# Two-layer graph network with layer normalisation and residuals over 1250 nodes

A Trainium2 kernel in raw Bass, and a series of changes to it. Each change is traced through the code, then its result is given.

Every engine walks the same list `STEPS` and acts on the steps it knows, so the list fixes the order of work in each engine's program. The tensor engine forms matrix products and transposes in PSUM groups numbered by `accs`. It uses six rotating banks, and `take` waits on `bank_free` before a bank is used again. ScalarE copies the high half of a result and VectorE subtracts it to get the low half; `acc_ready`, `hi_ready` and `bank_free` carry the order between the three engines. SBUF places are fixed by offset and shared by buffers of different phases, so loads from SP and the cuts of weights wait until the earlier owner of the bytes has been read.

## The inputs

The reference program's inputs, by name, type and shape:

~~~text
x: float32 [1250, 1024]
src: int32 [20000]
dst: int32 [20000]
edge_weight: float32 [20000]
L0_gnn_wenc: float32 [500, 1024]
L0_gnn_benc: float32 [500]
L0_gnn_wdec: float32 [1024, 500]
L0_gnn_bdec: float32 [1024]
L0_gnn_conv_weight: float32 [500, 500]
L0_gnn_lin_weight: float32 [500, 500]
L1_gnn_W: float32 [1024, 1024]
L1_gnn_b: float32 [1024]
~~~

## The kernel

This version passes the check below. Parts that the changes do not touch are left out, as marked.

~~~python
from contextlib import ExitStack
import concourse.bass as bass
from concourse import mybir
ALU = mybir.AluOpType
ACT = mybir.ActivationFunctionType
AX = mybir.AxisListType.X
F32 = mybir.dt.float32
F32R = mybir.dt.float32r
F16 = mybir.dt.float16
BF16 = mybir.dt.bfloat16
I32 = mybir.dt.int32
U32 = mybir.dt.uint32
NODES, D, F, EDGES = 1250, 1024, 500, 20000
P = 125
T = NODES // P
KD = D // 128
KF = F // P
W = 25
NW = NODES // W
WC = W * T
WT = P // W
B = 2 * P
NB = NODES // B
BW = B // W
ALIGN = 32
SLOTS = 4
ROW = SLOTS * 128
CH = EDGES // P
RING = 8
UNITS = 13
STG = 4
XBANKS = 6
AFTER = 3
LATE = 3
ZRING = 9
HSCALE = 1024.0
MAGIC = 12582912.0
EPS = 1e-5
KEY, SLO, WHI, WLO = range(4)
def schedule():
    def norms(b):
        return [("stats", 2 * b), ("stats", 2 * b + 1), ("norm", 2 * b), ("norm", 2 * b + 1)]
    steps = norms(0) + [("edges",), ("hot", 0)]
    dense = [("t", 0, q) for q in range(KD // 2)] + norms(1)
    for b in range(1, NB):
        dense += [("t", b, q) for q in range(KD // 2)]
        if b == 1:
            dense += norms(2) + [("cut", "we", k) for k in range(KD)] + norms(3) + norms(4)
        dense += [("e", b - 1, f) for f in range(KF)]
    dense += [("e", NB - 1, f) for f in range(KF)]
    dense += [("load", "wl")]
    dense += [("cut", "wc", k) for k in range(KF)]
    dense += [("g", t) for t in range(T - AFTER)]
    cost = {"stats": 1.2, "norm": 0.4, "cut": 0.6, "t": 0.8, "e": 2.5, "g": 3.0, "load": 0.0}
    total, spent, w = sum(cost[s[0]] for s in dense), 0.0, 0
    for s in dense + [("end",)]:
        while w < NW and (w * total <= spent * NW or s[0] == "end"):
            steps += [("hot", w + 1)] * (w + 1 < NW) + [("win", w)]
            w += 1
        if s[0] != "end":
            steps += [s]
            spent += cost[s[0]]
    steps += [("general",)]
    steps += [("raw", 0)]
    for i in range(AFTER):
        steps += [("cut", "wl", k) for k in range(KF) if k % AFTER == i]
        steps += [("g", T - AFTER + i)]
    for n in range(NB):
        if n:
            steps += [("raw", n)]
        steps += [("unit", n, k) for k in range(T)] + [("s", n)]
        if n == 0:
            steps += [("degrees",)]
    steps += [("counts", 0)]
    steps += [("cut", "wd", k) for k in range(KF)]
    steps += [("c", 0, q) for q in range(3)]
    for t in range(T):
        steps += [("p", t), ("stats1", t)]
        counts = [("counts", t + 1)] + [("c", t + 1, q) for q in range(3)] if t + 1 < T - LATE else []
        steps += counts[:2] + [("norm1", t)] + counts[2:]
        steps += [("h1lo", t)]
    steps += [("load", "w1")]
    for t in range(T - LATE, T):
        steps += [("counts", t)] + [("c", t, q) for q in range(3)]
    steps += [("flag",), ("bias",)]
    for b in range(NB):
        for k in range(1 if b else 0, KD):
            if b == 0 and k >= KD // 2:
                steps += [("cut", "w1", k - KD // 2)]
            steps += [("z", b, k)]
        if b == 0:
            steps += [("cut", "w1", k) for k in range(KD // 2, KD)]
        if b + 1 < NB:
            steps += [("z", b + 1, 0)]
        steps += [("o", 2 * b + j) for j in range(2)]
    return steps
def build(nc, x, rows_src, rows_dst, rows_w, nat_src, nat_dst, nat_w,
          wenc, benc, wdec, bdec, wconv, wlin, w1, b1, out):
    adj = nc.dram_tensor("adj_scratch", (P, NW, 2 * WC), F32).ap()
    x1d = nc.dram_tensor("x1_scratch", (NODES, D), F32).ap()
# ... lines 101 to 103 left out
    STEPS = schedule()
    banks_of = {}
    accs, his, n_bank = {}, {}, 0
    for s in STEPS:
        if s[0] in "tegspczo" or s[0] in ("bias",):
            names = {"s": [(*s, f) for f in range(KF)] if s[0] == "s" else None,
                     "p": [(*s, i) for i in range(2)], "o": [(*s, i) for i in range(2)]}.get(s[0]) or [s]
# ... lines 111 to 116 left out
    with ExitStack() as ctx:
        base = (nc.sbuf_base + 31) // 32 * 32
        def at(name, shape, dt, off):
            assert base + off <= nc.sbuf_usable_end
            return nc.alloc_sbuf_tensor_at(name, shape, dt, offset=base + off)
        def sem(name):
            return ctx.enter_context(nc.semaphore(name))
        top = [0]
        def small(name, shape, dt):
            n = 1
            for s in shape[1:]:
                n *= s
            off = top[0]
            top[0] += (n * (2 if dt in (F16, BF16) else 4) + 31) // 32 * 32
            return at(name, shape, dt, off)
# ... lines 132 to 163 left out
        CST = 20480
        assert top[0] <= CST, top[0]
        R1, R2, R3, R4, R5, R6, R7 = CST, 61440, 93440, 125440, 165440, 181440, 201920
        KEEP = 209920
        h0 = at("h0", [P, T, D], F32, R1)
        we = [at(f"we{i}", [128, KD, F], F32R, R2 + 16000 * i) for i in range(2)]
        h0T = [[at(f"h0T{b}{i}", [128, KD, B], F32R, R3 + 16000 * b + 8000 * i) for i in range(2)] for b in range(2)]
        hT = [at(f"hT{i}", [P, KF, NODES], F32R, R4 + 20000 * i) for i in range(2)]
        wc = [at(f"wc{i}", [P, KF, F], F32R, R5 + 8000 * i) for i in range(2)]
        sig = at("sig", [P, 2, B], F32, KEEP)
        ei = [at(f"ei{i}", [NW, ROW], I32, R4 + 2048 * i) for i in range(2)]
# ... lines 175 to 181 left out
        below = at("below", [NW // 10, 10, NW], F32, R4 + 2048 * 11 + 10016)
        hist = at("hist", [NW // 10, 10], F32, R4 + 2048 * 11 + 12032)
        o_key = at("o_key", [128, RING, WC], F32R, R6)
        o_src = [at(f"o_src{i}", [128, RING, 128], F32R, R6 + RING * WC * 4 + RING * 512 * i) for i in range(3)]
        stage = at("stage", [P, STG, 2 * WC], F32, R7)
        gen_i = [at(f"gen_i{i}", [P, CH], I32, R3 + 640 * i) for i in range(2)]
        gen = [at(f"gen{i}", [P, CH], F32, R3 + 640 * (2 + i)) for i in range(9)]
        g_ = [at(f"g{i}", [P, T, F], F32R, R1 + 20000 * i) for i in range(2)]
        wl = [at(f"wl{i}", [P, KF, F], F32R, R2 + 8000 * i) for i in range(2)]
        st = [at("st_hi", [P, KF, NODES], F32R, R2 + 16000), at("st_lo", [P, KF, NODES], F32R, R5)]
        oU = R2 + 16000 + 20000
        units = [at(f"unit{i}", [P, UNITS, B], F32R, oU + (UNITS * B * 4 + 31) // 32 * 32 * i) for i in range(2)]
        raw = at("raw", [P, 2, BW, W, T], F32, R5 + 20000)
        a2 = [at("a2_hi", [P, T, NODES], F16, R1), at("a2_lo", [P, T, NODES], F16, R5 - 25024)]
        x1 = at("x1", [P, 2, D], F32, R1 + 25024)
        craw = [at("craw0", [P, WT, W, T], F32, R1 + 25024 + 8192), at("craw1", [P, WT, W, T], F32, R5 + 20000 + 20480)]
        wd = [at("wd_hi", [P, KF, D], F32R, oU), at("wd_lo", [P, KF, D], F32R, R1 + 40320)]
        hr = at("hr", [P, D], F32, oU + 16384)
        h1 = [at("h1_hi", [P, T, D], F16, R5 - 25024 - 20480), at("h1_lo", [P, T, D], F16, R5 + 20000)]
        oW = R1 + 25024
        w1s = [at("w1_hi", [128, KD, D], F32R, oW), at("w1_lo", [128, KD, D], F32R, oW + 32768)]
        xo = at("xo", [P, 2, D], F32, oW + 65536)
        z = [at(f"z{i}", [128, ZRING, B], F32R, R5 + (4 * B * ZRING + 31) // 32 * 32 * i) for i in range(2)]
        bt = at("bt", [P, D], F32, R5 + 20000 + 20480)
        cut_of = {
            "we": (at("we_raw", [128, KD, F], F32, R2 + 16000), we),
            "wc": (at("wc_raw", [P, KF, F], F32, R5 + 8000), wc),
            "wl": (at("wl_raw", [P, KF, F], F32, R2 + 8000), wl),
            "wd": (at("wd_raw", [P, KF, D], F32, R1 + 40320), wd),
            "w1": (at("w1_raw", [128, KD, D], F32, oW + 32768), w1s),
        }
        assert oW + 65536 + 8192 <= R5 - 25024 - 20480 and R1 + 25024 + 8192 + 5024 <= R1 + 40320
        bank = [ctx.enter_context(nc.psum_tensor(f"bank{i}", [128, 512], F32)) for i in range(8)]
        wbank = bank[XBANKS:]
        GEN_STEPS = 7
# ... lines 217 to 219 left out
        x_in = [sem(f"x_in{t}") for t in range(T)]
        cut_in = {n: sem(f"{n}_in") for n in ("we", "wc", "wl", "wd", "w1_first", "w1_second")}
        raw_in = [sem(f"raw_in{i}") for i in range(2)]
        craw_in = [sem(f"craw_in{i}") for i in range(2)]
# ... lines 224 to 279 left out
        def acc_done(eng, g):
            eng.wait_ge(acc_ready, accs[g] + 1)
        def hi_done(eng, g):
            eng.wait_ge(hi_ready, his[g] + 1)
        def read_done(eng, g):
            eng.wait_ge(bank_free, accs[g] + 1)
        def cut_done(eng, name, k):
            eng.wait_ge(cut_ready, cuts["cut", name, k] + 1)
        def loaded(eng, name, k):
            if name == "w1":
                name = "w1_first" if k < KD // 2 else "w1_second"
            eng.wait_ge(cut_in[name], 16)
        def z_free(eng, b, k):
            i = b * KD + k - ZRING
            if i >= 0:
                acc_done(eng, ("o", 2 * (i // KD) + 1, 1))
        def unit_free(eng, u):
            n, k = divmod(u, T)
            if k == T - 1:
                acc_done(eng, ("s", n, KF - 1))
            else:
                eng.wait_ge(unit_used, n * (T - 1) + k + 1)
        @block.sync
        def _(sp):
# ... lines 304 to 312 left out
            def load_raw(n):
                if n >= 2:
                    sp.wait_ge(unit_ready, T * (n - 1))
                sp.dma_start(raw[:, n % 2, :, :, :].rearrange("p w d s -> p w (d s)"),
                             adj[:, BW * n:BW * (n + 1), WC:2 * WC]).then_inc(raw_in[n % 2], 16)
            def load_x(t):
                if t >= 2:
                    sp.wait_ge(x1_out[t % 2], 16 * (t // 2))
                    sp.wait_ge(relu_ready, T + t - 1)
                sp.dma_start(x1[:, t % 2, :], x_t[:, t, :]).then_inc(xb_in[t % 2], 16)
            def load_counts(k):
                if k >= 2:
                    acc_done(sp, ("c", k - 2, 2))
                sp.dma_start(craw[k % 2][:].rearrange("p w d s -> p w (d s)"),
                             adj[:, WT * k:WT * (k + 1), 0:WC]).then_inc(craw_in[k % 2], 16)
            for s in STEPS:
                if s[0] == "win":
# ... lines 330 to 332 left out
                elif s[0] == "general":
# ... lines 334 to 336 left out
                    m = sp.value_load(missed[0:1, 0:1], min_val=0, max_val=1)
                    with sp.If(m != 0):
                        acc_done(sp, ("e", NB - 1, KF - 1))
                        for i, a in enumerate((nat_src, nat_dst)):
# ... lines 341 to 345 left out
                elif s == ("load", "wl"):
                    acc_done(sp, ("e", NB - 1, KF - 1))
                    sp.dma_start(cut_of["wl"][0][:], wlin.rearrange("(k p) f -> p k f", p=P)).then_inc(cut_in["wl"], 16)
                elif s == ("load", "w1"):
                    acc_done(sp, ("p", T - 1, 1))
                    for h, name in enumerate(("w1_first", "w1_second")):
                        ks = slice(KD // 2 * h, KD // 2 * (h + 1))
                        sp.dma_start(cut_of["w1"][0][:, ks, :],
                                     w1.rearrange("(k p) f -> p k f", p=128)[:, ks, :]).then_inc(cut_in[name], 16)
                elif s[0] == "raw":
                    if s[1] == 0:
                        load_raw(0)
                    if s[1] + 1 < NB:
                        load_raw(s[1] + 1)
                elif s[0] == "s" and s[1] == NB - 1:
                    sp.wait_ge(unit_used, (NB - 1) * (T - 1) + 1)
                    sp.dma_start(cut_of["wd"][0][:], wdec.rearrange("(k p) f -> p k f", p=P)).then_inc(cut_in["wd"], 16)
                    acc_done(sp, ("s", NB - 1, KF - 1))
                    load_counts(0)
                    load_counts(1)
                    load_x(0)
                    load_x(1)
                elif s[0] == "norm1":
                    t = s[1]
                    read_done(sp, ("p", t, 1))
                    sp.dma_start(x1_t[:, t, :], x1[:, t % 2, :]).then_inc(x1_out[t % 2], 16)
                    if t + 2 < T:
                        load_x(t + 2)
                elif s[0] == "c" and s[2] == 2 and s[1] + 2 < T:
                    load_counts(s[1] + 2)
                elif s[0] == "o":
                    t = s[1]
                    if t == 0:
                        for i in range(2):
                            sp.wait_ge(x1_out[i], 16 * (T // 2))
                        sp.wait_ge(h1_ready, T)
                    if t >= 2:
                        sp.wait_ge(out_done[t % 2], 16 * (t // 2))
                    sp.dma_start(xo[:, t % 2, :], x1_t[:, t, :]).then_inc(xo_in[t % 2], 16)
                    if t >= 1:
                        read_done(sp, ("o", t - 1, 1))
                        sp.dma_start(out_t[:, t - 1, :], xo[:, (t - 1) % 2, :]).then_inc(out_done[(t - 1) % 2], 16)
            read_done(sp, ("o", T - 1, 1))
            sp.dma_start(out_t[:, T - 1, :], xo[:, (T - 1) % 2, :]).then_inc(out_done[(T - 1) % 2], 16)
            for i in range(2):
                sp.wait_ge(out_done[i], 16 * (T // 2))
        @block.gpsimd
        def _(pool):
            def iota(o, pattern, first, step):
                nc.gpsimd.iota(o, pattern, base=first, channel_multiplier=step,
                               allow_small_or_imprecise_dtypes=True).then_inc(iotas, 1)
            iota(lane[:], [[1, 128]], 0, 0)
            iota(pcol[:], [[0, 1]], 0, 1)
# ... lines 399 to 445 left out
        def _(act):
            for s in STEPS:
# ... lines 448 to 452 left out
                elif s[0] in ("stats", "stats1"):
                    t = s[1]
                    act.wait_ge(iotas, 9)
                    act.wait_ge(mv_ready, T * (s[0] == "stats1") + t + 1)
                    nc.scalar.activation(std[:, t:t + 1], mv[:, t, 1:2], ACT.Sqrt, bias=epsc[:]).then_inc(std_ready, 1)
                elif s[0] == "degrees":
                    act.wait_ge(deg_sums, 1)
                    nc.scalar.activation(dsq[:], deg[:], ACT.Sqrt).then_inc(dsq_ready, 1)
                elif s[0] == "cut":
                    raw_w, parts = cut_of[s[1]]
                    loaded(act, s[1], s[2])
                    if s[1:] == ("w1", 0):
                        acc_done(act, ("c", T - 1, 2))
                        for i in range(2):
                            act.wait_ge(x1_out[i], 16 * (T // 2))
                        act.wait_ge(h1_ready, T)
                    if s[1:] == ("wd", 0):
                        acc_done(act, ("s", NB - 1, KF - 1))
                    nc.scalar.copy(parts[0][:, s[2], :], raw_w[:, s[2], :]).then_inc(cut_hi, 1)
                elif s[0] == "t":
                    b, q = s[1:]
# ... lines 474 to 478 left out
                elif s[0] == "e":
# ... lines 480 to 489 left out
                    nc.scalar.activation(hT[0][:, f, B * b:B * (b + 1)], ps, ACT.Sigmoid,
                                         bias=benc_c[:, f:f + 1]).then_inc(hi_ready, 1)
                elif s[0] == "g":
                    t = s[1]
# ... lines 494 to 544 left out
                elif s[0] == "norm1":
                    t = s[1]
                    act.wait_ge(rstd_ready, T + t + 1)
                    if t >= 1:
                        act.wait_ge(h1_ready, t)
                    nc.scalar.activation(hr[:], x1[:, t % 2, :], ACT.Relu, bias=nbias[:, t:t + 1],
                                         scale=rstd[:, t:t + 1])
                    nc.scalar.activation(h1[0][:, t, :], x1[:, t % 2, :], ACT.Relu, bias=nbias[:, t:t + 1],
                                         scale=rstd[:, t:t + 1]).then_inc(relu_ready, 1)
                elif s[0] == "c":
                    k, q = s[1:]
                    c0, c1 = 4 * P * q, min(4 * P * (q + 1), NODES)
                    acc_done(act, s)
                    nc.scalar.copy(a2[0][:, k, c0:c1], bank[banks_of[s]][0:P, 0:c1 - c0]).then_inc(hi_ready, 1)
                elif s[0] == "z":
                    b, k = s[1:]
                    acc_done(act, s)
                    z_free(act, b, k)
                    nc.scalar.copy(z[0][:, (b * KD + k) % ZRING, :], bank[banks_of[s]][:, 0:B]).then_inc(hi_ready, 1)
                elif s[0] == "o":
                    t = s[1]
# ... lines 566 to 570 left out
        def _(dve):
            chain = [0]
            v = nc.vector
            def link(ins):
                chain[0] += 1
                ins.then_inc(vec, 1)
                dve.wait_ge(vec, chain[0])
            def divide(o, tmp, a, n):
                link(v.tensor_scalar(tmp, a, 1.0 / n, -(n - 1) / (2.0 * n), ALU.mult, ALU.add))
                link(v.tensor_scalar(o, tmp, MAGIC, MAGIC, ALU.add, ALU.subtract))
            def statistics(t, src):
                for i in range(2):
                    ins = v.bn_stats(stats[:, t % 2, i, :], src[:, 512 * i:512 * (i + 1)])
                link(ins)
                v.bn_aggr(mv[:, t, :], stats[:, t % 2, :, :].rearrange("p a b -> p (a b)")).then_inc(mv_ready, 1)
            def norm(t, scaled):
                dve.wait_ge(mv_ready, T * scaled + t + 1)
                dve.wait_ge(std_ready, T * scaled + t + 1)
                r, m = rstd[:, t:t + 1], nbias[:, t:t + 1]
                link(v.reciprocal(r, std[:, t:t + 1]))
                if scaled:
                    link(v.tensor_tensor(r, r, dis_s[:, t:t + 1], ALU.mult))
                v.scalar_tensor_tensor(m, mv[:, t, 0:1], -1.0, r, ALU.mult, ALU.mult).then_inc(rstd_ready, 1)
# ... lines 594 to 611 left out
            for s in STEPS:
# ... lines 613 to 682 left out
                        def glink(ins):
                            n[0] += 1
                            ins.then_inc(gen_fields, 1)
                            dve.wait_ge(gen_fields, n[0])
# ... lines 687 to 718 left out
                        hi_done(dve, g)
                        v.tensor_tensor(st[1][:, f, B * n:B * (n + 1)], bank[banks_of[g]][0:P, 0:B],
                                        st[0][:, f, B * n:B * (n + 1)].bitcast(F32), ALU.subtract).then_inc(bank_free, 1)
                elif s[0] == "degrees":
                    dve.wait_ge(deg_ready, 1)
                    link(v.tensor_reduce(deg[:], dacc[:].rearrange("p (d s) -> p s d", s=T), AX, ALU.add))
                    v.tensor_scalar(deg[:], deg[:], 1.0, None, ALU.add).then_inc(deg_sums, 1)
                    dve.wait_ge(dsq_ready, 1)
                    link(v.reciprocal(dis[:], dsq[:]))
                    v.tensor_scalar(dis_u[:], dis[:], 1.0 / HSCALE, None, ALU.mult)
                    link(v.tensor_scalar(dis_s[:], dis[:], HSCALE, None, ALU.mult))
                    link(v.tensor_copy(dis16[:, :, 0], dis_s[:]))
                    v.tensor_tensor(dis16[:, :, 1], dis_s[:], dis16[:, :, 0], ALU.subtract).then_inc(dis_ready, 1)
                    link(v.tensor_reduce(degmax[:], deg[:], AX, ALU.max))
                    v.tensor_scalar(degmax[:], degmax[:], 2048.0, None, ALU.is_gt).then_inc(deg_large, 1)
                    dve.wait_ge(flag_acc, 1)
                    v.tensor_scalar(flag[:], bank[6][0:1, 0:1], 0.0, None, ALU.is_gt).then_inc(flag_ready, 1)
                    dve.wait_ge(dis_ready, 1)
                elif s[0] == "p":
                    t = s[1]
                    dve.wait_ge(xb_ready, t + 1)
                    for i in range(2):
                        g = ("p", t, i)
                        acc_done(dve, g)
                        ins = v.tensor_tensor(x1[:, t % 2, 512 * i:512 * (i + 1)], bank[banks_of[g]][0:P, :],
                                              x1[:, t % 2, 512 * i:512 * (i + 1)], ALU.add).then_inc(bank_free, 1)
                elif s[0] == "stats1":
                    read_done(dve, ("p", s[1], 1))
                    statistics(s[1], x1[:, s[1] % 2, :])
                elif s[0] == "norm1":
                    norm(s[1], 1)
                elif s[0] == "h1lo":
                    t = s[1]
                    dve.wait_ge(relu_ready, T + t + 1)
                    v.tensor_tensor(h1[1][:, t, :], hr[:], h1[0][:, t, :], ALU.subtract).then_inc(h1_ready, 1)
                elif s[0] == "c":
                    k, q = s[1:]
                    c0, c1 = 4 * P * q, min(4 * P * (q + 1), NODES)
                    hi_done(dve, s)
                    v.tensor_tensor(a2[1][:, k, c0:c1], bank[banks_of[s]][0:P, 0:c1 - c0], a2[0][:, k, c0:c1],
                                    ALU.subtract).then_inc(bank_free, 1)
                elif s[0] == "bias":
                    acc_done(dve, s)
                    pc = bank[banks_of[s]][0:P, 0:2 * T].rearrange("p (t i) -> p t i", i=2)
                    v.tensor_reduce(csum[:], pc, AX, ALU.add).then_inc(bank_free, 1)
                    read_done(dve, s)
                    v.tensor_tensor(cb[:], csum[:], dis_u[:], ALU.mult).then_inc(cb_ready, 1)
                elif s[0] == "z":
                    b, k = s[1:]
                    hi_done(dve, s)
                    slot = (b * KD + k) % ZRING
                    v.tensor_tensor(z[1][:, slot, :], bank[banks_of[s]][:, 0:B], z[0][:, slot, :].bitcast(F32),
                                    ALU.subtract).then_inc(bank_free, 1)
                elif s[0] == "o":
# ... lines 773 to 775 left out
                        g = ("o", t, i)
                        acc_done(dve, g)
                        xs = xo[:, t % 2, 512 * i:512 * (i + 1)]
                        v.scalar_tensor_tensor(xs, bank[banks_of[g]][0:P, :], dis_u[:, t:t + 1], xs, ALU.mult,
                                               ALU.add).then_inc(bank_free, 1)
        @block.tensor
        def _(pe):
            def take(g):
                if accs[g] >= XBANKS:
                    pe.wait_ge(bank_free, accs[g] - XBANKS + 1)
                return bank[banks_of[g]]
            def product(o, lhs, rhs, first, last):
                pe.matmul(o, lhs[0], rhs[0], start=first, stop=False, skip_group_check=True)
                pe.matmul(o, lhs[0], rhs[1], start=False, stop=False, skip_group_check=True)
                return pe.matmul(o, lhs[1], rhs[0], start=False, stop=last, skip_group_check=True)
            pe.wait_ge(onehots_nat, 1)
            for c in range(CH):
                ins = pe.matmul(bank[0][0:NW // 10, 0:10], nat_a[:, c, :], nat_b[:, c, :], start=(c == 0), stop=(c == CH - 1))
            ins.then_inc(hist_ready, 1)
            pe.wait_ge(hist_copied, 1)
            for c in range(10):
                ins = pe.matmul(bank[1][0:NW, 0:1], below[:, c, :], hist[:, c:c + 1], start=(c == 0), stop=(c == 9))
            ins.then_inc(starts_acc, 1)
            for s in STEPS:
                if s[0] == "edges":
                    pe.wait_ge(fields_ready, 1)
                    for i in range(4):
                        for j in range(SLOTS):
                            c = ((i % 2) * SLOTS + j) * NW
                            ins = pe.transpose(bank[2 + i // 2][:, c:c + NW], fld[:, i, 128 * j:128 * (j + 1)], ident[0:NW, 0:NW])
                    ins.then_inc(fields_turned, 1)
                    pe.wait_ge(fields_ready, 2)
                    pe.matmul(bank[4][0:1, 0:1], cap[:], ones[0:NW, 0:1], start=True, stop=True).then_inc(cap_acc, 1)
                    pe.wait_ge(missed_ready, 1)
                elif s[0] == "win":
                    w = s[1]
                    if w >= 2:
                        pe.wait_ge(stage_ready, w - 1)
                    o = wbank[w % 2]
                    for j in range(SLOTS):
# ... lines 816 to 819 left out
                        key = o_key[:, r, :]
                        pe.matmul(o[:, 0:WC], o_src[0][:, r, :], key, start=(j == 0), stop=(j == SLOTS - 1), skip_group_check=True)
                        pe.matmul(o[:, WC:2 * WC], o_src[1][:, r, :], key, start=False, stop=False, skip_group_check=True)
                        ins = pe.matmul(o[:, WC:2 * WC], o_src[2][:, r, :], key, start=False, stop=(j == SLOTS - 1),
                                        skip_group_check=True)
                        ins.then_inc(pair_used, 1)
                elif s[0] == "t":
# ... lines 827 to 829 left out
                    for i in range(2):
                        for j in range(2):
                            k, t = 2 * q + i, 2 * b + j
                            ins = pe.transpose(o[:, B * i + P * j:B * i + P * (j + 1)], h0[:, t, 128 * k:128 * (k + 1)],
                                               ident[0:P, 0:P])
                    ins.then_inc(acc_ready, 1)
                elif s[0] == "e":
                    b, f = s[1:]
                    o = take(s)[0:P, 0:B]
                    read_done(pe, ("t", b, KD // 2 - 1))
                    for k in range(KD):
                        cut_done(pe, "we", k)
                        ins = product(o, [we[i][:, k, P * f:P * (f + 1)] for i in range(2)],
                                      [h0T[b % 2][i][:, k, :] for i in range(2)], k == 0, k == KD - 1)
                    ins.then_inc(acc_ready, 1)
                elif s[0] == "g":
                    t = s[1]
                    o = take(s)[0:P, 0:F]
                    read_done(pe, ("e", t // 2, KF - 1))
                    for k in range(KF):
                        cut_done(pe, "wc", k)
                        ins = product(o, [hT[i][:, k, P * t:P * (t + 1)] for i in range(2)],
                                      [wc[i][:, k, :] for i in range(2)], k == 0, k == KF - 1)
                    ins.then_inc(acc_ready, 1)
                elif s[0] == "general":
                    pe.wait_ge(missed_ready, 1)
                    m = pe.value_load(missed[0:1, 0:1], min_val=0, max_val=1)
                    with pe.If(m != 0):
                        def pair(k, first):
                            pe.wait_ge(gen_pair, k + 1)
                            key, o = o_key[0:P, 0, :], wbank[0]
                            pe.matmul(o[:, 0:WC], o_src[0][0:P, 0, :], key, start=first, stop=False, skip_group_check=True)
                            pe.matmul(o[:, WC:2 * WC], o_src[1][0:P, 0, :], key, start=False, stop=False, skip_group_check=True)
                            pe.matmul(o[:, WC:2 * WC], o_src[2][0:P, 0, :], key, start=False, stop=False,
                                      skip_group_check=True).then_inc(gen_used, 1)
                        pe.wait_ge(stage_ready, NW)
                        with pe.Fori(0, NW) as w:
# ... lines 867 to 870 left out
                elif s[0] == "s":
# ... lines 872 to 880 left out
                    for k in range(T):
                        u = n * T + k
                        pe.wait_ge(unit_ready, u + 1)
                        for f in range(KF):
                            ins = product(o[f], [g_[i][:, k, P * f:P * (f + 1)] for i in range(2)],
                                          [units[i][:, u % UNITS, :] for i in range(2)], False, k == T - 1)
                            if k == T - 1:
                                ins.then_inc(acc_ready, 1)
                        if k < T - 1:
                            ins.then_inc(unit_used, 1)
                elif s[0] == "p":
                    t = s[1]
                    for i in range(2):
                        g = ("p", t, i)
                        o = take(g)[0:P, :]
                        read_done(pe, ("s", t // 2, KF - 1))
                        for k in range(KF):
                            cut_done(pe, "wd", k)
                            ins = product(o, [st[j][:, k, P * t:P * (t + 1)] for j in range(2)],
                                          [wd[j][:, k, 512 * i:512 * (i + 1)] for j in range(2)], k == 0, k == KF - 1)
                        ins.then_inc(acc_ready, 1)
                elif s[0] == "c":
                    k, q = s[1:]
                    o = take(s)
                    pe.wait_ge(diag_ready, k + 1)
                    tiles = range(4 * q, min(4 * q + 4, T))
                    for j, t in enumerate(tiles):
                        ins = pe.transpose(o[0:P, P * j:P * (j + 1)],
                                           craw[k % 2][:, :, :, t].rearrange("p w d -> p (w d)"), ident[0:P, 0:P])
                    ins.then_inc(acc_ready, 1)
                elif s[0] == "degrees":
                    pe.wait_ge(deg_large, 1)
                    pe.matmul(bank[6][0:1, 0:1], degmax[:], ones[0:P, 0:1], start=True, stop=True).then_inc(flag_acc, 1)
                elif s[0] == "flag":
                    pe.wait_ge(flag_ready, 1)
                    large = pe.value_load(flag[0:1, 0:1], min_val=0, max_val=1)
                elif s[0] == "bias":
                    o = take(s)
                    pe.wait_ge(dis_ready, 1)
                    read_done(pe, ("c", T - 2, 2))
                    for t in range(T):
                        def add(part, k, first, last):
                            return pe.matmul(o[0:P, 2 * t:2 * t + 2], a2[part][:, k, P * t:P * (t + 1)], dis16[:, k, :],
                                             start=first, stop=last, skip_group_check=True)
                        for k in range(T - 1):
                            add(0, k, k == 0, False)
                        with pe.If(large != 0):
                            for k in range(T):
                                add(1, k, False, False)
                        read_done(pe, ("c", T - 1, 2))
                        ins = add(0, T - 1, False, True)
                    ins.then_inc(acc_ready, 1)
                elif s[0] == "z":
                    b, f = s[1:]
                    o = take(s)[:, 0:B]
                    pe.wait_ge(h1_ready, T)
                    def add(part, k, first, last):
                        for i in range(2):
                            ins = pe.matmul(o, h1[i][:, k, 128 * f:128 * (f + 1)], a2[part][:, k, B * b:B * (b + 1)],
                                            start=first and i == 0, stop=last and i == 1, skip_group_check=True)
                        return ins
                    for k in range(T - 1):
                        add(0, k, k == 0, False)
                    with pe.If(large != 0):
                        for k in range(T):
                            add(1, k, False, False)
                    add(0, T - 1, False, True).then_inc(acc_ready, 1)
                elif s[0] == "o":
                    t = s[1]
                    for i in range(2):
                        g = ("o", t, i)
                        o = take(g)[0:P, :]
                        read_done(pe, ("z", t // 2, KD - 1))
                        c = P * (t % 2)
                        for k in range(KD):
                            cut_done(pe, "w1", k)
                            slot = (t // 2 * KD + k) % ZRING
                            ins = product(o, [z[j][:, slot, c:c + P] for j in range(2)],
                                          [w1s[j][:, k, 512 * i:512 * (i + 1)] for j in range(2)], k == 0, k == KD - 1)
                        ins.then_inc(acc_ready, 1)
def kernel(**inputs):
    import numpy as np
    import concourse.bacc as bacc
    from concourse.bass_utils import run_bass_kernel_spmd
    a = {k: np.ascontiguousarray(v) for k, v in inputs.items()}
    def rows(v, pad):
        v = np.concatenate([v, np.full(ROW + ALIGN, pad, v.dtype)])
        return np.ascontiguousarray(np.lib.stride_tricks.sliding_window_view(v, ROW)[0:EDGES + ALIGN:ALIGN])
    def natural(v):
        return np.ascontiguousarray(v.reshape(P, CH))
    arrays = {
        "x": a["x"],
        "rows_src": rows(a["src"], 0), "rows_dst": rows(a["dst"], -1), "rows_w": rows(a["edge_weight"], 0),
        "nat_src": natural(a["src"]), "nat_dst": natural(a["dst"]), "nat_w": natural(a["edge_weight"]),
        "wenc": np.ascontiguousarray(a["L0_gnn_wenc"].T), "benc": np.ascontiguousarray(a["L0_gnn_benc"].reshape(KF, P).T),
        "wdec": np.ascontiguousarray(a["L0_gnn_wdec"].T), "bdec": a["L0_gnn_bdec"].reshape(1, D),
        "wconv": a["L0_gnn_conv_weight"], "wlin": np.ascontiguousarray(a["L0_gnn_lin_weight"].T),
        "w1": np.ascontiguousarray(a["L1_gnn_W"].T), "b1": a["L1_gnn_b"].reshape(1, D),
    }
    nc = bacc.Bacc("TRN2", target_bir_lowering=False, num_devices=1)
    args = [nc.dram_tensor(n, v.shape, mybir.dt.from_np(v.dtype), kind="ExternalInput").ap() for n, v in arrays.items()]
    out = nc.dram_tensor("out", (NODES, D), F32, kind="ExternalOutput").ap()
    build(nc, *args, out)
    r = run_bass_kernel_spmd(nc, [arrays], core_ids=[0])
    return r.results[0]["out"]
~~~

## The check

Each version is built for the chip and then run in the instruction-level simulator with its race detector on. The run must end, and the outputs must be finite and agree with the reference within bounds. A version can fail by a data race (a PSUM bank conflict among them), a semaphore race, a deadlock, NaN or inf, wrong values, a read of memory that it has not written, or a refusal by the build. The simulator fills memory that was never written with NaN and refuses most reads of bytes that still belong to an earlier tile.

## Change 1, to the kernel above

~~~diff
--- before.py
+++ after.py
@@ -69,11 +69,12 @@
         if n:
             steps += [("raw", n)]
         steps += [("unit", n, k) for k in range(T)] + [("s", n)]
-        if n == 0:
-            steps += [("degrees",)]
+        if n < 2:
+            steps += [("degrees",), ("large",)][n:n + 1]
     steps += [("counts", 0)]
-    steps += [("cut", "wd", k) for k in range(KF)]
+    steps += [("cut", "wd", k) for k in range(KF // 2)]
     steps += [("c", 0, q) for q in range(3)]
+    steps += [("cut", "wd", k) for k in range(KF // 2, KF)]
     for t in range(T):
         steps += [("p", t), ("stats1", t)]
         counts = [("counts", t + 1)] + [("c", t + 1, q) for q in range(3)] if t + 1 < T - LATE else []
~~~

The change adds a `("large",)` step after the second `("s", n)` step and moves the last two `wd` cuts behind the `("c", 0, q)` steps. Two things are to be checked: whether the engines agree on the order and counts of `cut_hi`, `cut_ready` and `hi_ready` across the split cuts, and whether a `("large",)` step leaves every engine's program and the bank numbering intact.

`STEPS` now holds the `wd` cuts 0 and 1, then `("c", 0, 0)` to `("c", 0, 2)`, then cuts 2 and 3. No other cut lies between, so the sequence of cuts and the numbers in `cuts["cut", name, k]` are unchanged. ScalarE counts a cut on `cut_hi` and a `c` copy on `hi_ready`, so moving one kind past the other reorders neither counter. The guard `s[1:] == ("wd", 0)` still stands on the first of the four. The transposes of `("c", 0, q)` wait for `diag_ready` and a free bank, and the first `cut_done(pe, "wd", k)` is in `("p", 0)`, behind both halves. No circle can form.

`[("degrees",), ("large",)][n:n + 1]` yields `("degrees",)` at n = 0 and `("large",)` at n = 1. The test `s[0] in "tegspczo"` looks for a substring, and "large" is none, so the step takes no group number and no bank. The product over `degmax` and the write of `flag` both remain under `elif s[0] == "degrees"`, so `flag_acc` and `flag_ready` each reach 1 as required.

Verdict: it passes the check.

Result: the version passed the check.

## Change 2, to the kernel above

~~~diff
--- before.py
+++ after.py
@@ -194,7 +194,7 @@
         raw = at("raw", [P, 2, BW, W, T], F32, R5 + 20000)
         a2 = [at("a2_hi", [P, T, NODES], F16, R1), at("a2_lo", [P, T, NODES], F16, R5 - 25024)]
         x1 = at("x1", [P, 2, D], F32, R1 + 25024)
-        craw = [at("craw0", [P, WT, W, T], F32, R1 + 25024 + 8192), at("craw1", [P, WT, W, T], F32, R5 + 20000 + 20480)]
+        craw = [at("craw0", [P, WT, W, T], F32, R5 + 20000 + 20480), at("craw1", [P, WT, W, T], F32, R1 + 25024 + 8192)]
         wd = [at("wd_hi", [P, KF, D], F32R, oU), at("wd_lo", [P, KF, D], F32R, R1 + 40320)]
         hr = at("hr", [P, D], F32, oU + 16384)
         h1 = [at("h1_hi", [P, T, D], F16, R5 - 25024 - 20480), at("h1_lo", [P, T, D], F16, R5 + 20000)]
~~~

The change exchanges the SBUF addresses of the two `craw` buffers, so that even count blocks use the place of the odd ones and the reverse. Two things are to be checked: whether the write of `bt` comes after the last read of the `craw` buffer that shares its bytes, and whether `craw1` is written only after `g_` is dead and read before `w1_hi` covers it.

`bt` and `craw0` now both begin at `R5 + 20000 + 20480`, where the odd blocks stood. The even blocks end with the transposes of `("c", 8, 2)`, the odd ones with `("c", 9, 2)`. The write of `bt` is untouched, and the kernel above passes with it behind the reads of block 9. Block 8 is earlier in the tensor engine's program, and the Trainium skill (TensorE: Matmul & The Clock Gate) states that matmuls complete in program order. The same order therefore covers block 8.

`craw1` now takes 5000 bytes from R1 + 33216, inside `g_[1]`, which spans R1 + 20000 to R1 + 40000. Both first loads follow `acc_done(sp, ("s", NB - 1, KF - 1))` with no wait between them, so the last products over `g_` are complete. Refills wait on `("c", k - 2, 2)`, which has the same parity and so the same buffer. `w1_hi` spans R1 + 25024 to R1 + 57792. Its first cut waits `acc_done(act, ("c", T - 1, 2))`, which is the last read of `craw1`.

Verdict: it passes the check.

Result: the version passed the check.

## Change 3, on top of change 1

~~~diff
--- before.py
+++ after.py
@@ -31,7 +31,7 @@
 STG = 4
 XBANKS = 6
 AFTER = 3
-LATE = 3
+LATE = 1
 ZRING = 9
 HSCALE = 1024.0
 MAGIC = 12582912.0
@@ -40,7 +40,7 @@
 def schedule():
     def norms(b):
         return [("stats", 2 * b), ("stats", 2 * b + 1), ("norm", 2 * b), ("norm", 2 * b + 1)]
-    steps = norms(0) + [("edges",), ("hot", 0)]
+    steps = norms(0) + [("edges",), ("hot", 0), ("hot", 1)]
     dense = [("t", 0, q) for q in range(KD // 2)] + norms(1)
     for b in range(1, NB):
         dense += [("t", b, q) for q in range(KD // 2)]
@@ -55,7 +55,7 @@
     total, spent, w = sum(cost[s[0]] for s in dense), 0.0, 0
     for s in dense + [("end",)]:
         while w < NW and (w * total <= spent * NW or s[0] == "end"):
-            steps += [("hot", w + 1)] * (w + 1 < NW) + [("win", w)]
+            steps += [("win", w)] + [("hot", w + 2)] * (w + 2 < NW)
             w += 1
         if s[0] != "end":
             steps += [s]
@@ -195,7 +195,7 @@
         raw = at("raw", [P, 2, BW, W, T], F32, R5 + 20000)
         a2 = [at("a2_hi", [P, T, NODES], F16, R1), at("a2_lo", [P, T, NODES], F16, R5 - 25024)]
         x1 = at("x1", [P, 2, D], F32, R1 + 25024)
-        craw = [at("craw0", [P, WT, W, T], F32, R1 + 25024 + 8192), at("craw1", [P, WT, W, T], F32, R5 + 20000 + 20480)]
+        craw = [at("craw0", [P, WT, W, T], F32, R5 + 20000 + 20480), at("craw1", [P, WT, W, T], F32, R1 + 25024 + 8192)]
         wd = [at("wd_hi", [P, KF, D], F32R, oU), at("wd_lo", [P, KF, D], F32R, R1 + 40320)]
         hr = at("hr", [P, D], F32, oU + 16384)
         h1 = [at("h1_hi", [P, T, D], F16, R5 - 25024 - 20480), at("h1_lo", [P, T, D], F16, R5 + 20000)]
@@ -361,10 +361,10 @@
                 elif s[0] == "s" and s[1] == NB - 1:
                     sp.wait_ge(unit_used, (NB - 1) * (T - 1) + 1)
                     sp.dma_start(cut_of["wd"][0][:], wdec.rearrange("(k p) f -> p k f", p=P)).then_inc(cut_in["wd"], 16)
+                    load_counts(0)
                     acc_done(sp, ("s", NB - 1, KF - 1))
-                    load_counts(0)
+                    load_x(0)
                     load_counts(1)
-                    load_x(0)
                     load_x(1)
                 elif s[0] == "norm1":
                     t = s[1]
@@ -732,9 +732,10 @@
                     v.tensor_tensor(dis16[:, :, 1], dis_s[:], dis16[:, :, 0], ALU.subtract).then_inc(dis_ready, 1)
                     link(v.tensor_reduce(degmax[:], deg[:], AX, ALU.max))
                     v.tensor_scalar(degmax[:], degmax[:], 2048.0, None, ALU.is_gt).then_inc(deg_large, 1)
+                    dve.wait_ge(dis_ready, 1)
+                elif s[0] == "large":
                     dve.wait_ge(flag_acc, 1)
                     v.tensor_scalar(flag[:], bank[6][0:1, 0:1], 0.0, None, ALU.is_gt).then_inc(flag_ready, 1)
-                    dve.wait_ge(dis_ready, 1)
                 elif s[0] == "p":
                     t = s[1]
                     dve.wait_ge(xb_ready, t + 1)
@@ -789,6 +790,44 @@
                 pe.matmul(o, lhs[0], rhs[0], start=first, stop=False, skip_group_check=True)
                 pe.matmul(o, lhs[0], rhs[1], start=False, stop=False, skip_group_check=True)
                 return pe.matmul(o, lhs[1], rhs[0], start=False, stop=last, skip_group_check=True)
+            def layer1(parts):
+                for s in STEPS[STEPS.index(("flag",)) + 1:]:
+                    if s[0] == "bias":
+                        o = take(s)
+                        pe.wait_ge(dis_ready, 1)
+                        for k in range(T):
+                            read_done(pe, ("c", k, 2))
+                            for t in range(T):
+                                for part in parts:
+                                    ins = pe.matmul(o[0:P, 2 * t:2 * t + 2], a2[part][:, k, P * t:P * (t + 1)],
+                                                    dis16[:, k, :], start=(k == 0 and t == 0 and part == 0),
+                                                    stop=(k == T - 1 and part == parts[-1]), skip_group_check=True)
+                        ins.then_inc(acc_ready, 1)
+                    elif s[0] == "z":
+                        b, f = s[1:]
+                        o = take(s)[:, 0:B]
+                        pe.wait_ge(h1_ready, T)
+                        for k in range(T):
+                            for part in parts:
+                                for i in range(2):
+                                    ins = pe.matmul(o, h1[i][:, k, 128 * f:128 * (f + 1)], a2[part][:, k, B * b:B * (b + 1)],
+                                                    start=(k == 0 and part == 0 and i == 0),
+                                                    stop=(k == T - 1 and part == parts[-1] and i == 1),
+                                                    skip_group_check=True)
+                        ins.then_inc(acc_ready, 1)
+                    elif s[0] == "o":
+                        t = s[1]
+                        for i in range(2):
+                            g = ("o", t, i)
+                            o = take(g)[0:P, :]
+                            read_done(pe, ("z", t // 2, KD - 1))
+                            c = P * (t % 2)
+                            for k in range(KD):
+                                cut_done(pe, "w1", k)
+                                slot = (t // 2 * KD + k) % ZRING
+                                ins = product(o, [z[j][:, slot, c:c + P] for j in range(2)],
+                                              [w1s[j][:, k, 512 * i:512 * (i + 1)] for j in range(2)], k == 0, k == KD - 1)
+                            ins.then_inc(acc_ready, 1)
             pe.wait_ge(onehots_nat, 1)
             for c in range(CH):
                 ins = pe.matmul(bank[0][0:NW // 10, 0:10], nat_a[:, c, :], nat_b[:, c, :], start=(c == 0), stop=(c == CH - 1))
@@ -918,7 +957,6 @@
                 elif s[0] == "bias":
                     o = take(s)
                     pe.wait_ge(dis_ready, 1)
-                    read_done(pe, ("c", T - 2, 2))
                     for t in range(T):
                         def add(part, k, first, last):
                             return pe.matmul(o[0:P, 2 * t:2 * t + 2], a2[part][:, k, P * t:P * (t + 1)], dis16[:, k, :],
@@ -928,7 +966,6 @@
                         with pe.If(large != 0):
                             for k in range(T):
                                 add(1, k, False, False)
-                        read_done(pe, ("c", T - 1, 2))
                         ins = add(0, T - 1, False, True)
                     ins.then_inc(acc_ready, 1)
                 elif s[0] == "z":
~~~

The change sets `LATE` to 1, reorders the `hot` steps and early loads, swaps the `craw` addresses, splits the flag step, defines `layer1`, and drops two waits in `bias`. Two things are to be checked: whether the waits left before `bias` order its reads of `a2` after the writes of `("c", T - 1, q)`, and whether `craw0`'s bytes are free when `load_counts(0)` runs before `acc_done`.

With `LATE = 1` the last groups before `bias` are `("p", 8, 1)` at index 114, `("p", 9, 0)`, `("p", 9, 1)`, then `("c", 9, 0)` to `("c", 9, 2)` at 117 to 119. `bias` is 120, so `take(s)` waits for `bank_free` 120 - 6 + 1 = 115, the read of `("p", 8, 1)`. That covers block 8, whose last group is 112, and stops short of all of block 9. `dis_ready` and `flag_ready` were satisfied in the `s` phase.

At t = 0 the tensor engine runs `add(0, k, ...)` for k = 0 to 8 and goes straight on to `add(0, T - 1, False, True)`. ScalarE's copy for `("c", 9, 0)` is not awaited. Block 9 of `a2_hi` lies at R1 + 22500 to R1 + 25000, inside `g_[1]`, so the read reaches bytes still owned by `g_[1]`. On a chip, old `g_` bits could enter the sum.

`craw0` shares bytes with `stage` and `sig`, not with `g_`, and its early load still follows the `unit_used` wait for 37. That place does not decide.

Verdict: it reads memory that it has not written, or goes out of bounds.

Result: the version read memory that it had not written, or went out of bounds.

~~~text
RuntimeError: Attempt to read data for sbuf tensor a2_hi_136 (id: 93) accessed memory that's potentially conflicting with
  - g1_128 (line 122, 
~~~

## Change 4, to the kernel above

~~~diff
--- before.py
+++ after.py
@@ -917,7 +917,6 @@
                 elif s[0] == "bias":
                     o = take(s)
                     pe.wait_ge(dis_ready, 1)
-                    read_done(pe, ("c", T - 2, 2))
                     for t in range(T):
                         def add(part, k, first, last):
                             return pe.matmul(o[0:P, 2 * t:2 * t + 2], a2[part][:, k, P * t:P * (t + 1)], dis16[:, k, :],
~~~

The change removes the `read_done` wait on `("c", T - 2, 2)` from the `bias` step and keeps the one on `("c", T - 1, 2)` inside its loop. Two things are to be checked: whether the `bank_free` wait in `take(s)` covers the part of `a2[0][:, T - 2, :]` read at `t == 0`, and whether the remaining wait precedes all reads for later `t`.

The groups before `bias` number 20 `t`, 20 `e`, 10 `g`, 20 `s`, 20 `p` and 30 `c`, so `bias` is index 120 and `take(s)` waits for `bank_free` 115. Index 114 is `("c", 8, 0)`, whose columns `c0:c1` are 0:500. VectorE makes that increment on its subtract, after `hi_done(dve, s)`, so both ScalarE's write of `a2[0]` and the write of `a2[1]` are complete. VectorE is strict FIFO by the Trainium skill (PSUM — Partial Sum Buffer), so blocks 0 to 7, at lower indices, are complete too. At t = 0 the loop over `range(T - 1)` reads columns 0:125, all inside 0:500.

`read_done(pe, ("c", T - 1, 2))` still stands in the pass for t = 0, before `add(0, T - 1, False, True)`. It asks for `bank_free` 120, which includes indices 115 and 116, the remaining columns of block 8, and 117 to 119, all of block 9. The first read of a column from 500 up is at t = 4, four passes after that wait. Every `a2[0]` read is ordered. In the `large` branch at t = 0, blocks 0 to 8 of `a2[1]` are covered by the same count, and block 9 is read ahead of the wait just as in the kernel above.

Verdict: it passes the check.

Result: the version passed the check.
